# A change to a kernel

A Trainium2 kernel in raw Bass. Each change is traced through the code before it is run; then its result is given, and at the end why.

## The inputs

From the reference program:

~~~python
kernel_name = 'mk_gnn_resnorm_d4_gnn_r8_2c6a7d'
~~~

The reference program's inputs, by name, type and shape:

~~~text
x: float32 [12500, 32]
src: int32 [400000]
dst: int32 [400000]
edge_attr_2: float32 [400000, 2]
edge_attr_3: float32 [400000, 3]
edge_attr_5: float32 [400000, 5]
edge_weight: float32 [400000]
edge_weight1: float32 [400000, 1]
L0_gnn_W: float32 [6, 8, 8]
L1_gnn_weight: float32 [4, 4, 32, 32]
L2_gnn_g: float32 [32, 96]
L2_gnn_mu: float32 [3, 2]
L2_gnn_sigma: float32 [3, 2]
L2_gnn_root: float32 [32, 32]
L2_gnn_bias: float32 [32]
L3_gnn_w1: float32 [1, 64]
L3_gnn_b1: float32 [64]
L3_gnn_w2: float32 [64, 384]
L3_gnn_b2: float32 [384]
~~~

## The kernel

This version passes the check below. Parts that the changes do not touch are left out, as marked.

~~~python
import concourse.bass as bass
from concourse import mybir
from contextlib import ExitStack
import math
F32 = mybir.dt.float32
I32 = mybir.dt.int32
U32 = mybir.dt.uint32
BF16 = mybir.dt.bfloat16
ALU = mybir.AluOpType
ACT = mybir.ActivationFunctionType
AX = mybir.AxisListType
N, E = 12500, 400000
P = 128
TP = E // P
NP, NJ = 125, 100
T = 25
# ... lines 17 to 45 left out
class Count:
    def __init__(self, h):
        self.h, self.n, self.i, self.per, self.first = h, 0, None, 0, 0
    def up(self, by=1):
        self.n += by
        return self.h
    def now(self):
        return self.n if self.i is None else self.i * self.per + self.n
    def enter(self, i, per):
        self.i, self.per, self.first = i, per, self.n
    def leave(self, times):
        assert self.n - self.first == self.per, (self.n - self.first, self.per)
        self.n, self.i = self.first + times * self.per, None
def gnn_kernel(nc, x, src, dst, ea2, ea3, ea5, ew, ew1, W0, W1, G2, MU, SG, ROOT, BIAS, w1, b1, w2, b2, out):
    ctx = ExitStack()
    with ctx:
        ctx.enter_context(nc.allow_non_contiguous_dma(reason="small strided loads of weights and block heads"))
        def sb(name, shape, dt=F32):
            return ctx.enter_context(nc.sbuf_tensor("s_" + name, shape, dt))
# ... lines 65 to 67 left out
        def sem(name):
            if name not in sems:
                sems[name] = ctx.enter_context(nc.semaphore("m_" + name))
            return sems[name]
        scan_d = dram("scan", [E, 32])
        T0_d = dram("t0", [N, 128])
# ... lines 74 to 85 left out
        agg = sb("agg", [P, NJ * 32])
# ... lines 87 to 99 left out
        ident = sb("ident", [P, P])
# ... lines 101 to 111 left out
        w2r = sb("w2r", [P, 384])
# ... lines 113 to 128 left out
        psall = ctx.enter_context(nc.psum_tensor("psall", [P, 4096], F32))
        ps = [psall[:, 512 * i:512 * i + 512] for i in range(8)]
        dv = Count(sem("dv"))
# ... lines 132 to 135 left out
        mk = {}
        barriers = {}
        def barrier(e, name):
# ... lines 139 to 141 left out
            e.sem_inc(idle2 if name == "sync" else idle, 1)
        def held(e):
            e.sem_inc(idle, 1)
# ... lines 145 to 148 left out
        r3 = lambda a: a[0:NP, :].rearrange("p (j c) -> p j c", c=32)
        bj = lambda a: a[0:NP, :].unsqueeze(2).to_broadcast([NP, NJ, 32])
        C5 = NB // P
        cv = Carve()
# ... lines 153 to 166 left out
        cv = Carve()
# ... lines 168 to 180 left out
        iop = ps[7][:, 256:381]
        iob = iop.unsqueeze(1).to_broadcast([P, 5, 125])
        R5s = psall[:, 0:640].rearrange("p (s b) -> p s b", s=5)[:, :, 0:125]
        cv = Carve(4000)
        swa, swi, spos = cv(TP), cv(TP, I32), cv(TP)
        cv = Carve()
# ... lines 187 to 196 left out
        cv = Carve()
# ... lines 198 to 216 left out
        S1.tv = ps[7][:, 0:4 * T]
        S1.cen = ps[7][:, 200:204]
        S1.mr = psall[:, 2048:2048 + 32 * (T + 1)]
        S1.mrv = S1.mr.rearrange("p (f t) -> p f t", f=32)
        QUADS = [(4 * g, 4) for g in range(6)] + [(24, 1)]
        cv = Carve()
# ... lines 223 to 234 left out
        for layer in range(3):
# ... lines 236 to 248 left out
            L.mr = psall[:, 2048:2048 + 32 * (T + 1)]
# ... lines 250 to 253 left out
            L.sit = [a[:, :, 1:T + 1].rearrange("p f t -> p t f") for a in L.siv]
# ... lines 255 to 258 left out
            def ptmp(n, L=L):
# ... lines 260 to 262 left out
                return ps[6][:, o:o + T * n].rearrange("p (t c) -> p t c", t=T)
# ... lines 264 to 273 left out
            elif layer == 2:
# ... lines 275 to 277 left out
        cv = Carve()
        L3 = Layer()
        L3.gb = [cv(T * 32).rearrange("p (t c) -> p t c", t=T) for _ in range(4)]
        L3.idx = [cv(T, U32) for _ in range(4)]
        L3.fr = [cv(T * 9) for _ in range(2)]
        L3.HS = [cv(P * T) for _ in range(2)]
        L3.ds = [cv(P * T) for _ in range(2)]
        L3.sif, L3.sof, L3.mrf = ([cv(32 * (T + 1)) for _ in range(2)] for _ in range(3))
# ... lines 286 to 300 stand in the diff
        def bm2(a, n):
            return a.unsqueeze(2).to_broadcast([P, a.shape[1], n, a.shape[2]])
        def tt(i, k):
            return i * (T * BODY) + k * T
        def after(e):
            e.wait_ge(dv.h, dv.now())
# ... lines 307 to 327 left out
        def vector_setup(e):
# ... lines 329 to 335 left out
            e.tensor_reduce(fef[:, :], q2[:, 0:TP], AX.X, ALU.add).then_inc(dv.up(), 1)
# ... lines 337 to 342 left out
            e.tensor_scalar(dg, ident[:, :], dstf[:, 0:1], None, ALU.mult).then_inc(dv.up(), 1)
# ... lines 344 to 346 left out
            e.tensor_scalar(mfix[:, :], ps[0][:, 0:P], dstf[:, TP - 1:TP], None, ALU.is_equal).then_inc(dv.up(), 1)
# ... lines 348 to 357 left out
            e.tensor_copy(hh[0:NP], ps[1][0:NP, 0:NJ]).then_inc(dv.up(), 1)
# ... lines 359 to 362 left out
            e.tensor_copy(pidf[0:NP, :], ps[2][0:NP, 0:1]).then_inc(dv.up(), 1)
# ... lines 364 to 376 left out
        def vector_ends(e):
# ... lines 378 to 382 left out
            for j in range(NJ):
# ... lines 384 to 387 left out
                e.tensor_reduce(icf[0:NP, j:j + 1], junk[0:NP, 0:BL], AX.X, ALU.add).then_inc(dv.up(), 1)
# ... lines 389 to 421 left out
            e.memset(w2r[64:128, :], 0.0).then_inc(dv.up(), 1)
            after(e)
            wr = w2r[0:65, :].rearrange("h (b u q v) -> h b u q v", b=3, u=8, q=2)
# ... lines 425 to 435 left out
        def vector_split_src(e):
# ... lines 437 to 444 left out
            e.memset(agg[:, 0:1724], 0.0).then_inc(dv.up(), 1)
            after(e)
            e.memset(agg[:, 0:924].rearrange("p (t c) -> p t c", c=33)[:, :, 32:33], -1.0).then_inc(dv.up(), 1)
        def onehot(e, n, sl):
            return e.tensor_tensor(O[sl], h5[:, :, bass.ds(n, 1)].to_broadcast([P, 5, 125]), iob, ALU.is_equal)
        def vector_starts(e):
            e.tensor_copy(hb_.rearrange("p (s b) -> p s b", s=5), R5s).then_inc(dv.up(), 1)
            after(e)
            e.tensor_reduce(tot, hv.rearrange("p s b -> p b s"), AX.X, ALU.add).then_inc(dv.up(), 1)
# ... lines 454 to 478 left out
            for b in range(0, 125, 25):
# ... lines 480 to 484 left out
                e.tensor_reduce(bst[0:NP, 0:27], big.rearrange("p (t b) -> p t b", t=27), AX.X, ALU.add).then_inc(dv.up(), 1)
# ... lines 486 to 492 left out
            e.tensor_scalar(lst[0:NP, 0:1], ps[6][0:NP, 0:1], -1.0, None, ALU.add).then_inc(dv.up(), 1)
            e.tensor_scalar(lst[0:NP, 1:2], ps[6][0:NP, 1:2], 0.0, float(5 * E), ALU.is_equal, ALU.mult).then_inc(dv.up(), 1)
            e.tensor_scalar(gof[0:NP, 3:4], ps[6][0:NP, 1:2], -1.0, ps[6][0:NP, 0:1], ALU.mult, ALU.add).then_inc(dv.up(), 1)
# ... lines 496 to 501 left out
            e.tensor_reduce(mean[0:NP, 0:1], gof[0:NP, 0:3], AX.X, ALU.add).then_inc(dv.up(), 1)
# ... lines 503 to 517 left out
        def vector_chunk1(e, c, i, k):
            s4, s2 = k % 4, k % 2
            n0 = dv.n
            def up(ins, name=None):
                ins.then_inc(dv.up(), 1)
                if name:
                    ST[name] = dv.n - n0
# ... lines 525 to 532 left out
            def outer(t0, t1, name):
                up(e.tensor_tensor(xb[:, t0:t1], so_[:, t0:t1].unsqueeze(2).to_broadcast([P, t1 - t0, 4, 32]),
                                   tv[:, t0:t1].unsqueeze(3).to_broadcast([P, t1 - t0, 4, 32]), ALU.mult), name)
# ... lines 536 to 538 left out
            def rank(q):
# ... lines 540 to 543 left out
                up(e.tensor_reduce(pq[:, 5 * q:5 * q + 5].unsqueeze(2), tm, AX.X, ALU.add))
            def mix(g):
                t0, n = QUADS[g]
                yb = (k + g) % 2
                y = ps[2 + yb][:, 0:128 * n].rearrange("p (t o a) -> p t o a", t=n, a=4)
                w = S1.yw[yb][:, 0:128 * n]
                e.wait_ge(sem("p1_y"), c * 7 + (g + 3))
                up(e.tensor_tensor(w.rearrange("p (t o a) -> p t o a", t=n, a=4), y,
                                   tu[:, t0:t0 + n].unsqueeze(2).to_broadcast([P, n, 32, 4]), ALU.mult), f"mx{g}")
                prev()
                up(e.tensor_reduce(pay[:, t0:t0 + n, 0:32], w.rearrange("p (t o a) -> p t o a", t=n, a=4), AX.X, ALU.add))
# ... lines 555 to 572 left out
            e.wait_ge(sem(f"sc{s4}"), (0 if i is None else i * 400) + (416 if k == 4 else 16))
# ... lines 574 to 597 left out
        def vector_spread(e):
# ... lines 599 to 605 left out
            with e.Fori(0, 31) as i:
# ... lines 607 to 620 left out
        def vector_sums2(e, c, i, k, b):
# ... lines 622 to 626 left out
            for j in range(5):
# ... lines 628 to 630 left out
                e.scalar_tensor_tensor(out=F1.row[s2][:, NJ * t:NJ * t + NJ], in0=so_far, scalar=F1.ms[s2][:, t:t + 1],
                                       in1=ps[(k + b) % 2][:, NJ * j:NJ * j + NJ], op0=ALU.mult, op1=ALU.add).then_inc(dv.up(), 1)
        def vector_chunk2(e, c, i, k):
            i_ = 0 if i is None else i
            vector_rows2(e, i_, k, 0)
            if i is None:
                e.wait_ge(dv.h, v2_rows(0, 0))
                e.sem_inc(dv.up(5), 5)
# ... lines 639 to 643 left out
        def vector_fold(e):
# ... lines 645 to 649 left out
            with e.Fori(0, NC1 // 4) as i:
# ... lines 651 to 653 left out
            e.sem_inc(dv.h, 1)
            vector_sums2(e, NC1 - 1, NC1 // 4 - 1, 4, 4)
            dv.n = v2_sum(NC1 - 1, 4)
        def vector_table2(e):
# ... lines 658 to 662 left out
            for g in range(25):
                for q in range(4):
# ... lines 665 to 667 left out
                    e.tensor_tensor(xrv, xrv, ps[n % 6][0:NP, 96:128], ALU.add).then_inc(dv.up(), 1)
                    mk["t2", n] = dv.n
        def vector_layer0(e, L, i, k):
# ... lines 671 to 677 left out
            S = L.sit[s2]
# ... lines 679 to 715 left out
            e.tensor_reduce(S[:, :, 8:32], w7.rearrange("p m t c -> p t c m"), AX.X, ALU.add).then_inc(dv.up(), 1)
            e.tensor_reduce(S[:, :, 0:8], w4, AX.X, ALU.add).then_inc(dv.up(), 1)
        def vector_directions(e, L, i, k):
# ... lines 719 to 727 left out
            e.tensor_reduce(n2, SQ, AX.X, ALU.add).then_inc(dv.up(), 1)
# ... lines 729 to 758 left out
        def vector_layer2(e, L, i, k):
# ... lines 760 to 772 left out
            e.tensor_reduce(GS, DV, AX.X, ALU.add).then_inc(dv.up(), 1)
            mk[2, "gs", k] = dv.n
            wv = L.work.rearrange("p (q c) -> p q c", c=32)
            e.wait_ge(sem("ac_gs"), i * 5 + k + 1)
            e.wait_ge(sem(f"g2_{s}"), nth3(i, k) * 400)
            e.tensor_tensor(
                wv, g0.rearrange("p t (q c) -> p (t q) c", c=32),
                L.GSP.rearrange("p t (q o) -> p (t q) o", o=1).to_broadcast([P, 3 * T, 32]), ALU.mult).then_inc(dv.up(), 1)
# ... lines 781 to 791 stand in the diff
            f_ = L3.gb[k % 4][:, :, 8:32].rearrange("p t (v j) -> p t v j", v=8)
            return e.tensor_tensor(L3.gp[j].rearrange("p (t c v) -> p t c v", t=T, c=3), f_[:, :, :, j].unsqueeze(2).to_broadcast([P, T, 3, 8]),
                                   frp[k % 2][:, :, :, j:j + 1].to_broadcast([P, T, 3, 8]), ALU.mult)
        def back3(e, k, q):
            Sv = L3.sums[k % 2][:, :, 8:32].rearrange("p t (c u) -> p t c u", c=3)
            return e.tensor_tensor(L3.bp[q].rearrange("p (t u o) -> p t u o", t=T, u=8), Sv[:, :, q].unsqueeze(3).to_broadcast([P, T, 8, 3]),
                                   frp[k % 2][:, :, q].unsqueeze(2).to_broadcast([P, T, 8, 3]), ALU.mult)
        def vector_chunk3(e, c, i, k, first=False, last=False):
            s2, p2 = k % 2, (k - 1) % 2
# ... lines 801 to 817 stand in the diff
                e.tensor_tensor(
                    pr[:, :, 256:512], Rg[:, :, 256:384].unsqueeze(2).to_broadcast([P, n, 2, 128]),
                    L3.GE[s2][:, t0:t0 + n].rearrange("p t a v -> p (t a) v").unsqueeze(2).to_broadcast([P, 2 * n, 8, 16]), ALU.mult).then_inc(dv.up(), 1)
# ... lines 821 to 899 stand in the diff
            for a in range(2):
                e.memset(L3.sof[a], 0.0).then_inc(dv.up(), 1)
                e.memset(L3.mr[a][:, :, 0:1], 0.0).then_inc(dv.up(), 1)
                e.memset(L3.HS[a][64:128], 0.0).then_inc(dv.up(), 1)
                after(e)
                e.memset(L3.HS[a][64:65], 1.0).then_inc(dv.up(), 1)
            after(e)
            barrier(e, "vector")
            e.wait_ge(sem("g3_0"), 400)
# ... lines 909 to 919 stand in the diff
            with e.Fori(0, 30) as i:
                for k in range(1, 5):
                    vector_chunk3(e, i * 4 + k, i, k)
            for k in range(1, 5):
                vector_chunk3(e, 120 + k, 30, k, last=k == 4)
            dv.n = mk["base3"] + 125 * PER3
            n = 0
            for name in BACK3:
                e.wait_ge(dv.h, mk["base3"] + 125 * PER3 + n)
                if AT3[name] - 1 > n:
                    e.sem_inc(dv.h, AT3[name] - 1 - n)
                vector_back3(e, 125, 125, name)
                n = AT3[name]
            dv.n = v3(125, "sc")
        vector_body = {0: vector_layer0, 2: vector_layer2}
        DV_CHUNK = {0: 27, 2: 25}
        def vector_edges(e, layer):
# ... lines 937 to 942 left out
            with e.Fori(0, IT) as i:
# ... lines 944 to 957 left out
        def vector_ends_of(e, layer):
            barrier(e, "vector")
            if layer != 1:
# ... lines 961 to 963 left out
                e.memset(agg[0:NP, :], 0.0).then_inc(dv.up(), 1)
                e.wait_ge(sem(f"pe_tail{layer}"), 1)
                e.wait_ge(sem(f"frow{layer}"), 16)
                e.tensor_tensor(frow[:, :], frow[:, :], ps[7][:, 0:32], ALU.add).then_inc(dv.up(), 1)
# ... lines 968 to 970 left out
            else:
                e.memset(agg[0:NP, :], 0.0).then_inc(dv.up(), 1)
# ... lines 973 to 975 left out
            if layer == 1:
                for r in range(3):
                    e.wait_ge(sem("ld_tail"), 16 * 3)
                    after(e)
                    e.scalar_tensor_tensor(out=agg[0:NP, :], in0=F1.tail[r][0:NP], scalar=cross[0:NP, r:r + 1], in1=agg[0:NP, :], op0=ALU.mult, op1=ALU.add).then_inc(dv.up(), 1)
                after(e)
                e.tensor_tensor(r3(xs), r3(xs), agg[0:NP, :].rearrange("p (c j) -> p j c", c=32), ALU.add).then_inc(dv.up(), 1)
            elif layer == 2:
                e.tensor_tensor(r3(agg), r3(agg), bj(rc), ALU.mult).then_inc(dv.up(), 1)
                after(e)
                e.tensor_tensor(xs[0:NP, :], agg[0:NP, :], xr[0:NP, 0:NJ * 32], ALU.add).then_inc(dv.up(), 1)
            else:
                e.tensor_tensor(xs[0:NP, :], xs[0:NP, :], agg[0:NP, :], ALU.add).then_inc(dv.up(), 1)
            after(e)
            e.tensor_reduce(mean[0:NP, :], r3(xs), AX.X, ALU.add).then_inc(dv.up(), 1)
# ... lines 991 to 993 left out
            e.tensor_tensor(r3(xs), r3(xs), bj(mean), ALU.subtract).then_inc(dv.up(), 1)
# ... lines 995 to 997 left out
            e.tensor_reduce(var[0:NP, :], r3(ta), AX.X, ALU.add).then_inc(dv.up(), 1)
# ... lines 999 to 1004 left out
            e.tensor_tensor(r3(xs), r3(xs), bj(sd), ALU.mult).then_inc(dv.up(), 1)
# ... lines 1006 to 1045 left out
        def scalar_table(e, layer):
            _, st, xT = tb[layer]
            w = 128 if layer == 0 else 96
            for g in range(25):
# ... lines 1050 to 1053 left out
                e.activation(xT[s], ps[6 + s][:, 0:NP], ACT.Copy).then_inc(sem(f"t{layer}_xT"), 1)
                for q in range(4):
# ... lines 1056 to 1059 left out
                    e.activation(st[s][0:NP, w * q:w * q + w], ps[n % 6][0:NP, 0:w], ACT.Copy).then_inc(sem(f"t{layer}_out"), 1)
        def scalar_chunk1(e, c, i, k):
            i_ = 0 if i is None else i
            s4, s2 = k % 4, k % 2
            e.wait_ge(sem(f"sc{s4}"), (0 if i is None else i * 400) + (416 if k == 4 else 16))
            e.activation(S1.pay[s4].rearrange("p (t c) -> p t c", c=33)[:, :, 32:33], lo[:, bass.ds(c * T, T)].unsqueeze(2), ACT.Copy).then_inc(sem("p1_lo"), 1)
            e.wait_ge(sem(f"inj1_{s4}"), nth4(i_, k) * 16)
            e.wait_ge(dv.h, v1(c - 1, "scan"))
            e.activation(S1.siv[s2][:, :, 1:T + 1].rearrange("p f t -> p t f"), S1.inj[s4].rearrange("p (t f) -> p t f", t=T), ACT.Copy)
            e.activation(S1.mrv[:, :, 1:T + 1], mask[:, bass.ds(c * T, T)].unsqueeze(1).to_broadcast([P, 32, T]), ACT.Copy).then_inc(sem("p1_si"), 1)
# ... lines 1070 to 1073 left out
            for d, o_ in ((1, S1.tv), (0, S1.tu)):
                e.activation(o_.rearrange("p (t m) -> p t m", t=T), te[:, :, d], ACT.Relu, scale=-1.0 / H3C, bias=ones[:, 0:1]).then_inc(sem("p1_b"), 1)
            for g, (t0, n) in enumerate(QUADS):
# ... lines 1077 to 1079 left out
                e.activation(S1.xT[xb][:, 0:128 * n], ps[6][:, 0:128 * n], ACT.Copy).then_inc(sem("p1_x"), 1)
        def scalar_spread(e):
            e.sem_inc(sem("p1_b"), 2)
            e.sem_inc(sem("p1_si"), 4)
            e.sem_inc(sem("p1_x"), 1)
            barrier(e, "scalar")
            e.wait_ge(sem("ld_wt1"), 64)
            e.activation(S1.wt.rearrange("p (o a) -> p o a", a=4), S1.wl.rearrange("p (a o) -> p o a", a=4), ACT.Copy).then_inc(sem("p1_w"), 1)
            scalar_chunk1(e, 0, None, 0)
            with e.Fori(0, 31) as i:
                for k in range(1, 5):
                    scalar_chunk1(e, i * 4 + k, i, k)
        def scalar_chunk2(e, c, i, k):
            s2 = k % 2
            e.wait_ge(dv.h, v2_sum(c - 2, 4))
            e.activation(F1.ms[s2], xr[:, bass.ds(c * T, T)], ACT.Copy).then_inc(sem("q_m"), 1)
            if i is not None:
                scalar_store2(e, c - 1, k - 1)
        def scalar_store2(e, c, k):
            e.wait_ge(dv.h, v2_sum(c, 4))
            e.sem_inc(idle2, 1)
            e.dma_start(fold_d.rearrange("(p t) n -> p (t n)", p=P)[:, bass.ds(c * (T * NJ), T * NJ)] if not isinstance(c, int) else
                        fold_d.rearrange("(p t) n -> p (t n)", p=P)[:, c * (T * NJ):(c + 1) * (T * NJ)], F1.row[k % 2]).then_inc(sem(f"rowd1_{k % 2}"), 16)
        def scalar_fold(e):
            for a in range(2):
                e.sem_inc(sem(f"rowd1_{a}"), 16)
            barrier(e, "scalar")
            scalar_chunk2(e, 0, None, 0)
            with e.Fori(0, NC1 // 4) as i:
# ... lines 1109 to 1112 left out
            e.wait_ge(sem("rowd1_1"), 16 * (NC1 // 2 + 1))
        def scalar_layer2(e, L, i, k):
            per = mk[2, "per"]
            e.wait_ge(dv.h, i * per + mk[2, "n2", k])
            e.activation(L.n2, L.n2, ACT.Sqrt).then_inc(sem("ac_n2"), 1)
            e.wait_ge(dv.h, i * per + mk[2, "gs", k])
            e.activation(L.GSP, L.GS, ACT.Exp, scale=-0.5).then_inc(sem("ac_gs"), 1)
# ... lines 1120 to 1141 stand in the diff
            e.wait_ge(sem(f"rowd3_{p2}"), nth2(i, k - 1) * 16)
            e.activation(L3.row[p2].rearrange("p (t f) -> p t f", t=T), L3.so[p2][:, :, 1:T + 1].rearrange("p f t -> p t f"), ACT.Copy).then_inc(sem("rowc3"), 1)
            e.wait_ge(sem("rowc3"), c + 2)
            at = (c - 1) * (T * 32)
            e.dma_start(scan_d.rearrange("(p t) f -> p (t f)", p=P)[:, at:at + T * 32] if isinstance(c, int) else
                        scan_d.rearrange("(p t) f -> p (t f)", p=P)[:, bass.ds(at, T * 32)], L3.row[p2]).then_inc(sem(f"rowd3_{p2}"), 16)
        def scalar_chunk3(e, c, i, k, first=False, last=False):
            if not first:
                scalar_part3(e, c, k)
# ... lines 1151 to 1172 stand in the diff
                    scalar_chunk3(e, i * 4 + k, i, k)
# ... lines 1174 to 1179 stand in the diff
        def scalar_edges(e, layer):
            L = layers[layer]
            barrier(e, "scalar")
            per = mk[layer, "per"]
            e.sem_inc(sem(f"rowc{layer}"), 2)
            for k in range(2):
                e.sem_inc(sem(f"rowd{layer}_{k}"), 16)
            with e.Fori(0, IT) as i:
                for k in range(BODY):
                    s2 = k % 2
                    e.wait_ge(dv.h, i * per + mk[layer, "scan", k - 1] if k else (i - 1) * per + mk[layer, "scan", BODY - 1])
                    e.activation(L.mrv[:, :, 1:T + 1], mask[:, bass.ds(tt(i, k), T)].unsqueeze(1).to_broadcast([P, 32, T]), ACT.Copy).then_inc(sem(f"am{layer}"), 1)
# ... lines 1192 to 1195 left out
                    e.activation(L.row[s2].rearrange("p (t f) -> p t f", t=T), L.sov[s2][:, :, 1:T + 1].rearrange("p f t -> p t f"), ACT.Copy).then_inc(sem(f"rowc{layer}"), 1)
# ... lines 1197 to 1227 left out
        def tensor_setup(e):
            e.wait_ge(dv.h, mk["dg"])
            e.matmul(ps[0][:, 0:P], ones[:, :], dg, start=True, stop=True).then_inc(sem("pe_setup"), 1)
            e.wait_ge(dv.h, mk["heads"])
            for c in range(C5):
                m = e.matmul(ps[1][0:NP, 0:NJ], ohh[:, c], ohl[:, c], start=c == 0, stop=c == C5 - 1)
            m.then_inc(sem("pe_setup"), 1)
            e.wait_ge(dv.h, mk["hcum"])
            e.matmul(ps[2][0:NP, 0:1], tri[0:NP, 0:NP], hcum[0:NP, NJ - 1:NJ], start=True, stop=True).then_inc(sem("pe_setup"), 1)
        def tensor_table(e, layer):
            wt, _, xT = tb[layer]
            e.wait_ge(sem(f"ld_wt{layer}"), 16 * 3)
            for g in range(25):
# ... lines 1241 to 1243 left out
                e.transpose(ps[6 + s][:, 0:NP], xs[0:NP, 128 * g:128 * g + 128], ident[0:NP, 0:NP]).then_inc(sem(f"t{layer}_tr"), 1)
                e.wait_ge(sem(f"t{layer}_xT"), g + 1)
                for q in range(4):
# ... lines 1247 to 1252 left out
                    e.matmul(ps[n % 6][0:NP, 0:128], xT[s][32 * q:32 * q + 32], wt[32 * q:32 * q + 32], start=True, stop=True).then_inc(sem(f"t{layer}_mm"), 1)
        def both(e, lhsT, rhs, start):
            e.matmul(R5s[:, 0:4], lhsT, rhs[:, 0:4], start=start, stop=True, skip_group_check=True)
            return e.matmul(R5s[:, 4], lhsT, rhs[:, 4], start=start, stop=True, skip_group_check=True)
        def tensor_starts(e):
# ... lines 1258 to 1260 left out
            e.matmul(ps[6][0:125, 0:1], cum[0:1, :], ones[0:1, 0:1], start=True, stop=True).then_inc(sem("pe_til"), 1)
            e.matmul(ps[6][0:125, 1:2], tls[0:1, :], ones[0:1, 0:1], start=True, stop=True).then_inc(sem("pe_til"), 1)
        def tensor_chunk1(e, c, k):
            def turn(g):
                t0, n = QUADS[g]
                e.wait_ge(dv.h, v1(c, "oA" if t0 < 12 else "oB"))
                e.wait_ge(sem("p1_x"), c * 7 + (g + 1))
                for t in range(n):
                    m = e.transpose(ps[6][:, 128 * t:128 * t + 128], S1.xb[:, 128 * (t0 + t):128 * (t0 + t) + 128], ident[:, :])
                m.then_inc(sem("p1_t"), 1)
            def weigh(g):
                t0, n = QUADS[g]
# ... lines 1273 to 1275 left out
                for t in range(n):
                    m = e.matmul(ps[2 + yb][:, 128 * t:128 * t + 128], S1.xT[yb][:, 128 * t:128 * t + 128], S1.wt, start=True, stop=True)
# ... lines 1278 to 1297 left out
        def tensor_spread(e):
            e.sem_inc(sem("p1_t"), 7)
            e.sem_inc(sem("p1_y"), 2)
# ... lines 1301 to 1303 left out
            with e.Fori(0, 31) as i:
# ... lines 1305 to 1310 left out
        def tensor_chunk2(e, c, k):
            s2 = k % 2
            for b in range(5):
                e.wait_ge(dv.h, v2_rows(c, b))
                for j in range(5):
                    for g in range(4):
                        m = e.matmul(ps[(k + b) % 2][32 * g:32 * g + 32, NJ * j:NJ * j + NJ], F1.rowv[s2][:, g, 5 * b + j, 0:32],
                                     F1.OHv[(k + b) % 2][:, g, j], start=True, stop=True)
                m.then_inc(sem("q_y"), 1)
        def tensor_fold(e):
            e.sem_inc(sem("q_y"), 10)
            barrier(e, "tensor")
            tensor_chunk2(e, 0, 0)
# ... lines 1324 to 1343 stand in the diff
                both(e, ones[0:1, :], zr[0:1].rearrange("p (a b) -> p a b", a=5)[:, :, 0:125], True).then_inc(sem("cnt_pe"), 5)
            barrier(e, "tensor")
            if layer == 0:
                with e.Fori(0, IT) as i:
                    for k in range(BODY):
                        tensor_layer0(e, L, i, k)
        def tensor_ends_of(e, layer):
            barrier(e, "tensor")
            if layer != 1:
                e.wait_ge(dv.h, mk[layer, "tails"])
                e.matmul(ps[7][:, 0:32], mfix[:, :], tails[:, :], start=True, stop=True).then_inc(sem(f"pe_tail{layer}"), 1)
# ... lines 1355 to 1378 left out
        def gpsimd_setup(e):
# ... lines 1380 to 1383 left out
            e.memset(ident[:, :], 0.0).then_inc(sem("po_setup"), 1)
            e.wait_ge(sem("po_setup"), 5)
            e.affine_select(out=ident[:, :], in_=ident[:, :], compare_op=ALU.not_equal, fill=1.0,
# ... lines 1387 to 1396 left out
        def gpsimd_chunk1(e, c, i, k):
# ... lines 1398 to 1402 left out
            for t in range(T):
                e.indirect_dma_start(
                    pay_d, bass.IndirectOffsetOnAxis(ap=S1.adr[s4][:, t:t + 1], axis=0), S1.pay[s4][:, 33 * t:33 * t + 33], None).then_inc(sem(f"sc{s4}"), 16)
        def gpsimd_spread(e):
            for s in range(4):
                e.indirect_dma_start(
                    S1.pay[s][:, 0:32], None, scan_d, bass.IndirectOffsetOnAxis(ap=fe[:, 0:1], axis=0)).then_inc(sem(f"sc{s}"), 16)
            barrier(e, "gpsimd")
            gpsimd_chunk1(e, 0, None, 0)
            with e.Fori(0, 31) as i:
                for k in range(1, 5):
                    gpsimd_chunk1(e, i * 4 + k, i, k)
            for s in range(4):
                e.wait_ge(sem(f"sc{s}"), (32 if s == 0 else 31) * 400 + 16)
            held(e)
        def gpsimd_chunk3(e, c, i, k):
# ... lines 1419 to 1421 left out
            e.wait_ge(dv.h, v3(c - 4, "mA0"))
# ... lines 1423 to 1426 left out
        def gpsimd_edges3(e):
            barrier(e, "gpsimd")
            gpsimd_chunk3(e, 0, 0, 0)
            with e.Fori(0, 31) as i:
                for k in range(1, 5):
                    gpsimd_chunk3(e, i * 4 + k, i, k)
        def gpsimd_edges(e, layer):
            L = layers[layer]
            barrier(e, "gpsimd")
            with e.Fori(0, IT) as i:
# ... lines 1437 to 1447 left out
        def gpsimd_ends_of(e, layer):
# ... lines 1449 to 1458 left out
            if layer == 1:
                for f in range(32):
                    e.indirect_dma_start(
                        agg[0:NP, NJ * f:NJ * f + NJ], None, fold_d,
                        bass.IndirectOffsetOnAxis(ap=endb[0:NP, f:f + 1], axis=0), bounds_check=P * Q1 - 1, oob_is_err=False).then_inc(sem("ng1"), 16)
                return
            for j in range(NJ):
                e.indirect_dma_start(
                    agg[0:NP, 32 * j:32 * j + 32], None, scan_d,
# ... lines 1468 to 1534 left out
        def sync_chunk1(e, c, k):
            s4 = k % 4
            e.wait_ge(sem("p1_si"), c + 1)
            e.sem_inc(idle2, 1)
            e.dma_start(S1.inj[s4], inj_d[0:E, :].rearrange("(p t) f -> p (t f)", p=P)[:, bass.ds(c * (32 * T), 32 * T)]).then_inc(sem(f"inj1_{s4}"), 16)
            e.wait_ge(dv.h, v1(c - 4, "tent"))
            e.sem_inc(idle2, 1)
            e.dma_start(S1.at[s4], ea2.rearrange("(p t) d -> p (t d)", p=P)[:, bass.ds(c * (2 * T), 2 * T)]).then_inc(sem(f"at1_{s4}"), 16)
        def sync_spread(e):
# ... lines 1544 to 1547 left out
            with e.Fori(0, 31) as i:
# ... lines 1549 to 1551 left out
        def sync_chunk2(e, c, k):
            s2 = k % 2
            e.wait_ge(sem("q_y"), c * 5 + 5)
            e.sem_inc(idle2, 1)
            e.dma_start(F1.rows[s2].rearrange("p (g w) -> p g w", g=4),
                        pay_d.rearrange("(p g q) c -> p g (q c)", p=P, g=4)[:, :, bass.ds(c * (33 * T), 33 * T)]).then_inc(sem(f"ro1_{s2}"), 16)
        def sync_fold(e):
            barrier(e, "sync")
            sync_chunk2(e, 0, 0)
            with e.Fori(0, NC1 // 4) as i:
                for k in range(1, 5):
                    sync_chunk2(e, i * 4 + k, k)
        def sync_rows3(e, c, i, k):
            s = k % 4
            e.wait_ge(dv.h, v3(c - 4, "mA0"))
            e.sem_inc(idle2, 1)
# ... lines 1568 to 1572 left out
        def sync_edges3(e):
# ... lines 1574 to 1577 left out
            with e.Fori(0, 31) as i:
                for k in range(1, 5):
# ... lines 1580 to 1582 left out
                    e.sem_inc(idle2, 1)
                    e.wait_ge(sem("ac_h"), c)
                    e.sem_inc(idle2, 1)
# ... lines 1586 to 1588 left out
        def sync_edges(e, layer):
            L = layers[layer]
            barrier(e, "sync")
            if layer == 2:
                for k in range(3):
                    e.sem_inc(sem(f"yst{k}"), 16)
            with e.Fori(0, IT) as i:
                for k in range(BODY):
# ... lines 1597 to 1600 left out
                    e.sem_inc(idle2, 1)
                    e.dma_start(L.idx[s].bitcast(I32), src_v[:, bass.ds(tt(i, k), T)]).then_inc(sem(f"ix{layer}_{s}"), 16)
                    if layer == 0:
                        for o, w_, a_ in ((0, 1, ew1), (1, 3, ea3), (4, 5, ea5)):
                            e.dma_start(L.at[s][:, o * T:(o + w_) * T], a_.rearrange("(p t) d -> p (t d)", p=P)[:, bass.ds(tt(i, k) * w_, T * w_)]).then_inc(sem(f"at0_{s}"), 16)
                        e.dma_start(pay_d.rearrange("(p t) c -> p (t c)", p=P)[:, bass.ds(i * 4356 + k * 858, 924 if k == 4 else 858)], agg[:, 0:924 if k == 4 else 858]).then_inc(sem("fill_p"), 16)
                        e.dma_start(inj_d[0:E, :].rearrange("(p t) f -> p (t f)", p=P)[:, bass.ds(tt(i, k) * 32, 800)], agg[:, 924:1724]).then_inc(sem("fill_z"), 16)
                    elif layer == 2:
                        e.dma_start(L.at[s], ea2.rearrange("(p t) d -> p (t d)", p=P)[:, bass.ds(tt(i, k) * 2, T * 2)]).then_inc(sem(f"at2_{s}"), 16)
                        e.wait_ge(dv.h, (i - ago) * per + mk[2, "Rn", b_])
                        e.sem_inc(idle2, 1)
                        e.dma_start(L.dirs[s], ea3.rearrange("(p t) d -> p (t d)", p=P)[:, bass.ds(tt(i, k) * 3, T * 3)]).then_inc(sem(f"dr2_{s}"), 16)
                    if layer == 2:
                        e.wait_ge(dv.h, i * per + mk[2, "Y", k])
                        e.sem_inc(idle2, 1)
# ... lines 1616 to 1619 left out
            if layer == 2:
                e.dma_start(Y_d[:, TP * 9:(TP + T) * 9], L.YS[1]).then_inc(sem("yst1"), 16)
                for k, last in ((0, 3), (1, 4), (2, 2)):
                    e.wait_ge(sem(f"yst{k}"), nth3(IT - 1, last) * 16 + (32 if k == 1 else 16))
# ... lines 1624 to 1698 left out
~~~

## The check

Each version is built for the chip and then run in the instruction-level simulator with its race detector on. The run must end, and the outputs must be finite and agree with the reference within bounds. A version can fail by a data race, a semaphore race, a deadlock, NaN or inf, wrong values, a read of memory that it has not written, or a refusal by the build. The simulator fills memory that was never written with NaN and refuses most reads of bytes that still belong to an earlier tile.

## Change 1, to the kernel above

~~~diff
--- before.py
+++ after.py
@@ -286,15 +286,19 @@
         L3.si, L3.so, L3.mr = ([a.rearrange("p (f t) -> p f t", f=32) for a in b] for b in (L3.sif, L3.sof, L3.mrf))
         L3.sit = [a[:, :, 1:T + 1].rearrange("p f t -> p t f") for a in L3.si]
         L3.row = [cv(32 * T) for _ in range(2)]
-        L3.prod = [cv(3 * 512).rearrange("p (t c) -> p t c", t=3) for _ in range(3)]
+        L3.prod = [cv(3 * 512).rearrange("p (t c) -> p t c", t=3) for _ in range(2)]
+        L3.prodP = agg[:, 0:3072].rearrange("p (t c) -> p t c", t=6)
         L3.sums = [cv(T * 32).rearrange("p (t c) -> p t c", t=T) for _ in range(2)]
         L3.G = [cv(T * 16).rearrange("p (t c) -> p t c", t=T) for _ in range(2)]
         L3.GE = [cv(T * 32).rearrange("p (t a c) -> p t a c", t=T, a=2) for _ in range(2)]
         L3.gp = [cv(T * 24) for _ in range(3)]
         L3.bp = [ta[:, T * 24 * a:T * 24 * (a + 1)] for a in range(3)]
-        L3.gv = L3.gp[1].rearrange("p (t c v) -> p t c v", t=T, c=3)
-        GROUPS = [(3 * g, 3) for g in range(8)] + [(24, 1)]
-        BANK = [3 * (g % 2) for g in range(8)] + [6]
+        GROUPS = [(5 * (g // 2) + 3 * (g % 2), 3 - g % 2) for g in range(10)]
+        BANK = [3 * (g % 2) for g in range(10)]
+        ONPE = (0, 2)
+        ONDVE = [g for g in range(10) if g not in ONPE]
+        L3.rot = psall[:, 2560:2560 + T * 24]
+        L3.vs = ps[6][:, 96:288]
         frp = [ps[7][:, 225 * a:225 * a + 225].rearrange("p (t c j) -> p t c j", t=T, c=3) for a in range(2)]
         def b3(a, n):
             return a.unsqueeze(3).to_broadcast([P, a.shape[1], a.shape[2], n])
@@ -781,11 +785,11 @@
             mk[2, "g", k] = dv.n
             after(e)
             e.tensor_reduce(L.sit[s2], L.work.rearrange("p (t q c) -> p t c q", t=T, q=3), AX.X, ALU.add).then_inc(dv.up(), 1)
-        ORDER = ("mA0 mB0 mA1 mB1 r0 bk0 mA2 mB2 r1 bk1 mA3 mB3 r2 bk2 ba mA4 mB4 r3 ca bs mA5 mB5 r4 sc al0 al1 "
-                 "mA6 mB6 r5 al2 aa mA7 mB7 r6 ag mA8 mB8 r7 r8").split()
+        ORDER = ("mA0 mB0 mA1 mB1 bk0 mA2 mB2 r1 bk1 mA3 mB3 bk2 mA4 mB4 r3 mA5 mB5 r4 al0 mA6 mB6 r5 ca sc al1 "
+                 "mA7 mB7 r6 al2 mA8 mB8 r7 mA9 mB9 r8 r9").split()
         PER3 = len(ORDER)
         AT3 = {name: n + 1 for n, name in enumerate(ORDER)}
-        BACK3, NEXT3 = ("bk0", "bk1", "bk2", "ba", "ca", "bs", "sc"), ("al0", "al1", "al2", "aa", "ag")
+        BACK3 = ("bk0", "bk1", "bk2", "ca", "sc")
         def v3(c, name):
             return c * PER3 + (mk["base3"] + AT3[name])
         def along3(e, k, j):
@@ -801,17 +805,22 @@
             R = psall[:, :].rearrange("p (b c) -> p b c", c=512)
             done = lambda name: e.wait_ge(dv.h, v3(c, name))
             done_before = lambda name: e.wait_ge(dv.h, v3(c - 1, name))
-            def skip(names):
-                done_before(ORDER[-1]) if names[0] == ORDER[0] else done(ORDER[AT3[names[0]] - 2])
-                e.sem_inc(dv.up(len(names)), len(names))
+            def skip(name):
+                done(ORDER[AT3[name] - 2])
+                e.sem_inc(dv.up(1), 1)
+            def prod(g):
+                return L3.prodP[:, 3 * ONPE.index(g):3 * ONPE.index(g) + 3] if g in ONPE else L3.prod[ONDVE.index(g) % 2][:, 0:GROUPS[g][1]]
             def mul(g):
                 t0, n = GROUPS[g]
                 Rg = R[:, BANK[g]:BANK[g] + n]
-                pr = L3.prod[g % 3][:, 0:n]
+                pr = prod(g)
                 if g == 0:
                     e.wait_ge(sem("ac_G"), c + 1)
-                e.wait_ge(sem("pe_r"), c * 25 + (t0 + n + 50))
-                done(f"r{g - 3}") if g > 2 else done_before(f"r{g + 6}")
+                    e.wait_ge(sem("pe_v"), c + 1)
+                e.wait_ge(sem("pe_r"), c * 10 + (g + 21))
+                if g in ONDVE:
+                    m = ONDVE.index(g)
+                    done(f"r{ONDVE[m - 2]}") if m > 1 else done_before(f"r{ONDVE[m + 6]}")
                 e.tensor_tensor(
                     pr[:, :, 0:256].rearrange("p t (b v) -> p t b v", v=16), Rg[:, :, 0:256].rearrange("p t (b v) -> p t b v", v=16),
                     L3.G[s2][:, t0:t0 + n].unsqueeze(2).to_broadcast([P, n, 16, 16]), ALU.mult).then_inc(dv.up(), 1)
@@ -821,79 +830,64 @@
             def red(g):
                 t0, n = GROUPS[g]
                 done(f"mB{g}")
-                if g == 0:
-                    e.wait_ge(sem("ac_0"), c)
+                if g == ONDVE[0]:
+                    e.wait_ge(sem("ac_B"), c + 1)
                 e.tensor_reduce(L3.sums[s2][:, t0:t0 + n].rearrange("p t c -> p (t c)"),
-                                L3.prod[g % 3][:, 0:n].rearrange("p t (b v) -> p (t b) v", v=16), AX.X, ALU.add).then_inc(dv.up(), 1)
+                                prod(g).rearrange("p t (b v) -> p (t b) v", v=16), AX.X, ALU.add).then_inc(dv.up(), 1)
             def along(j):
+                if last:
+                    skip(f"al{j}")
+                    return
                 if j == 0:
                     e.wait_ge(sem(f"g3_{(k + 1) % 4}"), nth4(i, k + 1) * 400)
                     e.wait_ge(sem("ac_M"), c + 2)
-                    done_before("ag")
+                    e.wait_ge(sem("pe_a"), c + 1)
                 along3(e, k + 1, j).then_inc(dv.up(), 1)
-            if first:
-                back_ = lambda *names: skip(names)
-            else:
-                back_ = lambda *names: [vector_back3(e, c, k, n) for n in names]
+            def back(name):
+                if first:
+                    skip(name)
+                else:
+                    vector_back3(e, c, k, name)
             mul(0)
             mul(1)
-            red(0)
-            back_("bk0")
+            back("bk0")
             mul(2)
             red(1)
-            back_("bk1")
+            back("bk1")
             mul(3)
-            red(2)
-            back_("bk2", "ba")
+            back("bk2")
             mul(4)
             red(3)
-            back_("ca", "bs")
             mul(5)
             red(4)
-            back_("sc")
-            if last:
-                skip(("al0", "al1"))
-            else:
-                along(0)
-                along(1)
+            along(0)
             mul(6)
             red(5)
-            if last:
-                skip(("al2", "aa"))
-            else:
-                along(2)
-                done("al1")
-                e.tensor_tensor(L3.gp[0], L3.gp[0], L3.gp[1], ALU.add).then_inc(dv.up(), 1)
+            back("ca")
+            back("sc")
+            along(1)
             mul(7)
             red(6)
-            if last:
-                skip(("ag",))
-            else:
-                done("aa")
-                e.wait_ge(sem("ac_G"), c + 1)
-                e.tensor_tensor(L3.gv, L3.gp[0].rearrange("p (t c v) -> p t c v", t=T, c=3),
-                                L3.gp[2].rearrange("p (t c v) -> p t c v", t=T, c=3), ALU.add).then_inc(dv.up(), 1)
+            along(2)
             mul(8)
             red(7)
+            mul(9)
             red(8)
+            red(9)
         def vector_back3(e, c, k, name):
             s2, p2 = k % 2, (k - 1) % 2
             if name in ("bk0", "bk1", "bk2"):
                 if name == "bk0":
-                    e.wait_ge(dv.h, v3(c - 1, "r8"))
+                    e.wait_ge(dv.h, v3(c - 1, "r9"))
+                    e.wait_ge(sem("ac_V"), c + 1)
+                    e.wait_ge(sem("pe_b"), c + 1)
                 back3(e, k - 1, int(name[2])).then_inc(dv.up(), 1)
-            elif name == "ba":
-                e.wait_ge(dv.h, v3(c, "bk1"))
-                e.tensor_tensor(L3.bp[0], L3.bp[0], L3.bp[1], ALU.add).then_inc(dv.up(), 1)
             elif name == "ca":
+                e.wait_ge(dv.h, v3(c - 1, "sc"))
                 e.tensor_copy(L3.si[p2][:, :, 0:1], L3.so[s2][:, :, T:T + 1]).then_inc(dv.up(), 1)
-            elif name == "bs":
-                e.wait_ge(dv.h, v3(c, "ba"))
-                bp = [a.rearrange("p (t u o) -> p t u o", t=T, u=8) for a in L3.bp]
-                e.tensor_tensor(L3.sit[p2][:, :, 8:32].rearrange("p t (u o) -> p t u o", u=8), bp[0], bp[2], ALU.add).then_inc(dv.up(), 1)
             else:
-                e.wait_ge(dv.h, v3(c, "bs"))
-                e.wait_ge(sem("ac_0"), c)
+                e.wait_ge(dv.h, v3(c, "ca"))
+                e.wait_ge(sem("ac_B"), c + 2)
                 e.wait_ge(sem("rowc3"), c)
                 e.tensor_tensor_scan(L3.sof[p2], L3.mrf[p2], L3.sif[p2], 0.0, ALU.mult, ALU.add).then_inc(dv.up(), 1)
         def vector_edges3(e):
@@ -909,11 +903,6 @@
             e.wait_ge(sem("ac_M"), 1)
             for j in range(3):
                 along3(e, 0, j).then_inc(dv.up(), 1)
-            after(e)
-            e.tensor_tensor(L3.gp[0], L3.gp[0], L3.gp[1], ALU.add).then_inc(dv.up(), 1)
-            after(e)
-            e.tensor_tensor(L3.gv, L3.gp[0].rearrange("p (t c v) -> p t c v", t=T, c=3),
-                            L3.gp[2].rearrange("p (t c v) -> p t c v", t=T, c=3), ALU.add).then_inc(dv.up(), 1)
             mk["base3"] = dv.n
             vector_chunk3(e, 0, 0, 0, first=True)
             assert dv.n == mk["base3"] + PER3
@@ -1120,22 +1109,32 @@
         def scalar_hidden3(e, i, k, c):
             s2 = k % 2
             e.wait_ge(sem(f"ds3_{s2}"), nth2(i, k) * 16)
-            e.wait_ge(sem("pe_r"), c * 25 + 25)
+            e.wait_ge(sem("pe_r"), c * 10 + 10)
             e.activation(L3.HS[s2][0:64], L3.ds[s2][0:64], ACT.Relu, scale=w1c[:, 0:1], bias=w1c[:, 1:2]).then_inc(sem("ac_h"), 1)
         def scalar_frames3(e, i, k):
             s2 = k % 2
             e.wait_ge(sem(f"fr3_{s2}"), nth2(i, k) * 16)
             e.activation(ps[7][:, 225 * s2:225 * s2 + 225], L3.fr[s2], ACT.Copy).then_inc(sem("ac_M"), 1)
-        def scalar_split3(e, k):
+        def scalar_split3(e, c, k):
             G, GE = L3.G[k % 2], L3.GE[k % 2]
+            gv = L3.rot.rearrange("p (t c v) -> p t c v", t=T, c=3)
+            e.wait_ge(sem("pe_a"), c + 1)
             e.activation(G[:, :, 0:8], L3.gb[k % 4][:, :, 0:8], ACT.Copy)
-            e.activation(G[:, :, 8:16], L3.gv[:, :, 0], ACT.Copy)
-            e.activation(GE[:, :, 0, 0:8], L3.gv[:, :, 2], ACT.Copy, scale=-1.0)
-            e.activation(GE[:, :, 1, 0:8], L3.gv[:, :, 1], ACT.Copy)
-            e.activation(GE[:, :, :, 8:16], L3.gv[:, :, 1:3], ACT.Copy).then_inc(sem("ac_G"), 1)
+            e.activation(G[:, :, 8:16], gv[:, :, 0], ACT.Copy)
+            e.activation(GE[:, :, 0, 0:8], gv[:, :, 2], ACT.Copy, scale=-1.0)
+            e.activation(GE[:, :, 1, 0:8], gv[:, :, 1], ACT.Copy)
+            e.activation(GE[:, :, :, 8:16], gv[:, :, 1:3], ACT.Copy).then_inc(sem("ac_G"), 1)
         def scalar_part3(e, c, k):
-            e.wait_ge(dv.h, v3(c - 1, "r8"))
-            e.activation(L3.sit[(k - 1) % 2][:, :, 0:8], L3.sums[(k - 1) % 2][:, :, 0:8], ACT.Copy).then_inc(sem("ac_0"), 1)
+            e.wait_ge(dv.h, v3(c - 1, "r9"))
+            e.wait_ge(sem("ac_V"), c + 1)
+            e.activation(L3.sit[(k - 1) % 2][:, :, 0:8], L3.sums[(k - 1) % 2][:, :, 0:8], ACT.Copy)
+        def scalar_vectors3(e, c, k):
+            e.wait_ge(sem("pe_b"), c + 2)
+            e.activation(L3.sit[(k - 1) % 2][:, :, 8:32], L3.rot.rearrange("p (t f) -> p t f", t=T), ACT.Copy).then_inc(sem("ac_B"), 1)
+        def scalar_sums3(e, c, k):
+            e.wait_ge(sem("pe_v"), c + 2)
+            e.activation(L3.sums[k % 2][:, 0:10].rearrange("p (a b) c -> p a (b c)", a=2)[:, :, 0:96],
+                         L3.vs.rearrange("p (a w) -> p a w", a=2), ACT.Copy).then_inc(sem("ac_V"), 1)
         def scalar_row3(e, c, i, k):
             p2 = (k - 1) % 2
             e.wait_ge(dv.h, v3(c, "sc"))
@@ -1151,22 +1150,26 @@
             e.activation(L3.mr[k % 2][:, :, 1:T + 1], mask[:, bass.ds(c * T, T)].unsqueeze(1).to_broadcast([P, 32, T]), ACT.Copy)
             if not last:
                 scalar_hidden3(e, i, k + 1, c + 1)
+            if not first:
+                scalar_vectors3(e, c, k)
+            if not last:
                 e.wait_ge(dv.h, v3(c, "bk2"))
                 scalar_frames3(e, i, k + 1)
             if not first:
                 scalar_row3(e, c, i, k)
+            scalar_sums3(e, c, k)
             if not last:
-                e.wait_ge(dv.h, v3(c, "ag"))
-                scalar_split3(e, k + 1)
+                scalar_split3(e, c + 1, k + 1)
         def scalar_edges3(e):
             barrier(e, "scalar")
             e.sem_inc(sem("rowc3"), 2)
+            e.sem_inc(sem("ac_B"), 2)
+            e.sem_inc(sem("ac_V"), 1)
             for a in range(2):
                 e.sem_inc(sem(f"rowd3_{a}"), 16)
             scalar_frames3(e, 0, 0)
             scalar_hidden3(e, 0, 0, 0)
-            e.wait_ge(dv.h, mk["base3"])
-            scalar_split3(e, 0)
+            scalar_split3(e, 0, 0)
             scalar_chunk3(e, 0, 0, 0, first=True)
             with e.Fori(0, 30) as i:
                 for k in range(1, 5):
@@ -1174,6 +1177,7 @@
             for k in range(1, 5):
                 scalar_chunk3(e, 120 + k, 30, k, last=k == 4)
             scalar_part3(e, 125, 125)
+            scalar_vectors3(e, 125, 125)
             scalar_row3(e, 125, 31, 1)
             e.wait_ge(sem("rowd3_0"), 16 * (63 + 1))
             e.wait_ge(sem("rowd3_1"), 16 * (62 + 1))
@@ -1324,20 +1328,81 @@
             with e.Fori(0, NC1 // 4) as i:
                 for k in range(1, 5):
                     tensor_chunk2(e, i * 4 + k, k)
-        def tensor_chunk3(e, c, k):
-            e.wait_ge(sem("ac_h"), c + 1)
+        def tensor_turn3(e, buf, j, name):
+            for a, b in ((0, 512), (512, T * 24)):
+                m = e.matmul(L3.rot[:, a:b], ident[:, :], buf[j][:, a:b], start=j == 0, stop=j == 2, skip_group_check=True)
+            if j == 2:
+                m.then_inc(sem(name), 1)
+        def tensor_chunk3(e, c, k, first=False, last=False):
             hv_ = L3.HS[k % 2].rearrange("h (p t) -> h p t", p=P)
-            for g, (t0, n) in enumerate(GROUPS):
-                e.wait_ge(dv.h, v3(c - 1, "mB8") if g == 8 else v3(c, f"mB{g - 2}") if g > 1 else v3(c - 1, f"mB{g + 6}"))
+            def radial(g):
+                t0, n = GROUPS[g]
+                if g == 0:
+                    e.wait_ge(sem("ac_h"), c + 1)
+                e.wait_ge(dv.h, v3(c, f"mB{g - 2}") if g > 1 else v3(c - 1, f"mB{g + 8}"))
                 for t in range(n):
-                    e.matmul(ps[BANK[g] + t][:, 0:384], hv_[:, :, t0 + t], w2r[:, :], start=True, stop=True).then_inc(sem("pe_r"), 1)
+                    m = e.matmul(ps[BANK[g] + t][:, 0:384], hv_[:, :, t0 + t], w2r[:, :], start=True, stop=True)
+                m.then_inc(sem("pe_r"), 1)
+            def back(q):
+                if first:
+                    return
+                if q == 0:
+                    e.wait_ge(sem("ac_G"), c + 1)
+                e.wait_ge(dv.h, v3(c, f"bk{q}"))
+                tensor_turn3(e, L3.bp, q, "pe_b")
+            def along(j):
+                if last:
+                    return
+                if j == 0:
+                    e.wait_ge(sem("ac_B"), c + 2)
+                e.wait_ge(dv.h, v3(c, f"al{j}"))
+                tensor_turn3(e, L3.gp, j, "pe_a")
+            def over_v(part):
+                if part == 0:
+                    e.wait_ge(dv.h, v3(c, "mB2"))
+                    e.wait_ge(sem("ac_V"), c + 1)
+                for v in range(4 * part, 4 * part + 4):
+                    m = e.matmul(L3.vs.rearrange("p (t b) -> p t b", t=6), ident[:, :], L3.prodP.rearrange("p t (b v) -> p t b v", v=16)[:, :, :, v],
+                                 start=v == 0, stop=v == 15, skip_group_check=True)
+                if part == 3:
+                    m.then_inc(sem("pe_v"), 1)
+            radial(0)
+            radial(1)
+            radial(2)
+            back(0)
+            radial(3)
+            radial(4)
+            back(1)
+            radial(5)
+            back(2)
+            over_v(0)
+            radial(6)
+            over_v(1)
+            radial(7)
+            along(0)
+            over_v(2)
+            radial(8)
+            along(1)
+            over_v(3)
+            radial(9)
+            along(2)
         def tensor_edges3(e):
-            e.sem_inc(sem("pe_r"), 50)
+            e.sem_inc(sem("pe_r"), 20)
+            e.sem_inc(sem("pe_b"), 2)
+            e.sem_inc(sem("pe_v"), 1)
             barrier(e, "tensor")
-            tensor_chunk3(e, 0, 0)
-            with e.Fori(0, 31) as i:
+            for j in range(3):
+                e.wait_ge(dv.h, mk["base3"] - 2 + j)
+                tensor_turn3(e, L3.gp, j, "pe_a")
+            tensor_chunk3(e, 0, 0, first=True)
+            with e.Fori(0, 30) as i:
                 for k in range(1, 5):
                     tensor_chunk3(e, i * 4 + k, k)
+            for k in range(1, 5):
+                tensor_chunk3(e, 120 + k, k, last=k == 4)
+            for q in range(3):
+                e.wait_ge(dv.h, v3(125, f"bk{q}"))
+                tensor_turn3(e, L3.bp, q, "pe_b")
         def tensor_edges(e, layer):
             L = layers[layer]
             if layer == 0:
~~~

### Trace

1. Hunks in order.
- Setup: `L3.prod` shrinks from 3 to 2 buffers. `L3.prodP` aliases `agg[:, 0:3072]`. There are ten groups on banks 0-2 (even g) and 3-4 (odd g). `L3.rot` is `psall[:, 2560:3160]` and `L3.vs` is `ps[6][:, 96:288]`.
- ORDER/BACK3: `ba`, `bs`, `aa`, `ag`, `r0` and `r2` go; `mA9`, `mB9` and `r9` come.
- vector_chunk3/back3: the sums of gp and bp leave the vector engine; waits on `pe_v`, `pe_a`, `pe_b`, `ac_B` and `ac_V` arrive.
- vector_edges3: the prologue adds are removed.
- scalar: `scalar_split3` reads `L3.rot`; `scalar_vectors3` and `scalar_sums3` are new; `ac_0` is gone.
- tensor: identity matmuls accumulate gp and bp into `rot`, and 16 slices of `prodP` into `vs`.

2. Groups. g=0 gives (0,3), g=1 (3,2), g=2 (5,3), g=9 (23,2), so t runs 0 to 24 with no gap. Banks 0-2 and 3-4 alternate. `pe_r` now counts one per group, starting at 20. `mul(g)` waits `c * 10 + (g + 21)`, so g=0 at c=0 waits 21, the first increment. `scalar_hidden3` for chunk c+1 waits 10c+20, which is every radial through chunk c-1, the last user of that HS half. These counts close.

3. DVE order against ORDER. The calls give mA0 mB0 mA1 mB1 bk0 mA2 mB2 r1 bk1 mA3 mB3 bk2 mA4 mB4 r3 mA5 mB5 r4 al0 mA6 mB6 r5 ca sc al1 mA7 mB7 r6 al2 mA8 mB8 r7 mA9 mB9 r8 r9, which matches. ONDVE is [1,3,4,5,6,7,8,9]. For m=0 the wait is `done_before("r8")` and for m=1 `r9`, the previous users of the two product buffers. Good.

4. Could the engines wait in a circle? Chunk c: PE `back(2)` needs bk2, which DVE issues after mul(3). `pe_b` then reaches c+2 (seeded 2, no increment at chunk 0, one per chunk from 1). ACT `scalar_vectors3` raises `ac_B` to c+2. DVE `sc` waits `ac_B` c+2; at c=0 `sc` is skipped and the seed of 2 serves PE. PE `along(0)` waits the same `ac_B` and al0; al0 waits `pe_a` c+1, given by the previous chunk or the prologue. `pe_v` reaches c+2 after `over_v(3)`, and ACT `sums3` follows the row, which needs `sc`. Nothing `sc` needs comes after `sums3` of the same chunk. No cycle appears.

5. Buffers reused. `mul(0)` waits `pe_v` c+1, so PE has finished reading `prodP`; `mul(2)` follows on the same engine. `red(1)` waits `ac_B` c+1, after ACT's read of the old `sums`. bk0 waits `pe_b` c+1, so PE has read the old bp. Each PE read waits `bk{q}`, `al{j}` or `mB2`. Is `agg` in use elsewhere in this phase? The printed lines clear it in `vector_ends_of` and use it in other phases; uses in omitted lines are not visible. `mul` writes all of `prodP` on 128 partitions before `over_v` reads it.

6. The new PSUM addresses. A bank is 512 fp32. `rot` starts at 2560 = 5·512, so its first 512 columns are bank 5 and `rot[:, 512:600]` is 3072..3159, columns 0..87 of bank 6. `vs` is columns 96..287 of bank 6. Each matmul stays within one bank: 512, 88 and 6·32=192 columns. The two accumulators therefore share bank 6, on all four quadrants.

7. Are the two accumulation groups in bank 6 ever open together? The PE program order in `tensor_chunk3` ends: `back(2)`, `over_v(0)`, `radial(6)`, `over_v(1)`, `radial(7)`, `along(0)`, `over_v(2)`, `radial(8)`, `along(1)`, `over_v(3)`, `radial(9)`, `along(2)`. The vs group opens at `start=v == 0` in `over_v(0)` and ends at v=15 in `over_v(3)`. `along(0)` calls `tensor_turn3(e, L3.gp, 0, "pe_a")`, whose second matmul writes `rot[:, 512:600]` with `start=j == 0`, true. So a start lands in bank 6 after v=7 and before v=8.

8. What that does. The Trainium skill's PSUM page states that a `first_mm` matmul clears the written bits, not the data, of the whole 2 KiB bank on the quadrants it writes, and that a later matmul without it overwrites where the bit is clear. By hand, chunk 0: v=0 overwrites vs, v=1..7 add, giving the sum of v 0..7. `along(0)` clears the bits of all 512 columns of bank 6 and sets only columns 0..87. v=8 (`start=False`) meets clear bits on columns 96..287 and overwrites. v=9..15 add. `vs` ends as the sum over v=8..15, half the terms.

9. Does anything restore the lost half? `scalar_sums3` copies `L3.vs` into `sums[:, 0:10]`, tokens 0..2 and 5..7 (96 of each 160 columns). Those are exactly groups 0 and 2, whose `red` was removed. No other line writes those tokens. They feed `sit` and `back3`, then the scan and the output. This happens in every chunk 0..123; only chunk 124, with `last=True`, skips `along`. `skip_group_check=True` silences the check of groups, so no refusal is to be expected there. The values stay finite.

10. The reverse question: does a vs start spoil `rot`? `over_v(0)` starts after `back(2)` has closed its group, and clearing bits leaves data alone. `along(1)` and `along(2)` find the bits of columns 0..87 set by `along(0)`, since `over_v(2)` and `over_v(3)` carry no start. `rot` sums correctly.

11. Engines in bank 6 together. `over_v(3)` raises `pe_v`; ACT's `sums3` reads bank 6 while PE may issue `along(2)` into columns 0..87 of it; `al2` does not wait `ac_V`. Likewise `vectors3` reads `rot` in bank 6 after `pe_b`, while `over_v(0)` waits only `mB2` and `ac_V` c+1. The columns are disjoint, but the PSUM page counts two engines on one bank and quadrant as a collision whatever the columns. It is a possible fault that depends on timing, and on whether the detector works by bank or by bytes.

12. Other operands. ACT and DVE read fp32 from PSUM, and PE reads `ident` and SBUF only. `prodP` sliced at stride 16 is a legal free-dimension pattern. The layer-3 `cv` carve shrinks by 1536 words per partition.

13. Weighing. The lost half of `vs` follows from PE program order alone, on every schedule and in 124 of 125 chunks. The bank overlap of step 11 needs simultaneous access, and a bank-level detector could report it first. The forecast is finite outputs that disagree with the reference, because `along(0)` starts a group in bank 6 amid the `over_v` accumulation; a bank conflict is the second possibility.

Verdict before the run: it gives wrong values (chance of passing: 10 in 100).

### Result

The version failed with a data race.

~~~text
PsumBankConflict: PSUM bank conflict (core 0): PE WRITE(psall) and the earlier Activation READ(psall) both use PSUM bank 6, partitions 0-31, and nothing orders them: the earlier instruction is Activation instruction #2965 and engine PE is only synchronized with Activation instructions through #2964.
Prior Instruction I-6388 : ACT Activation wait:S[m_pe_v]>=2 out=[dt.float32@s_arena_set+26214:[[34700, 128], [160, 2], [1, 96]]] in=[dt.float32@psall_set+3168:[[4096, 128], [1, 192]], 0, 1, 0] func=ActivationFunctionType.Copy  update:S[m_ac_V]++1
Current Instruction I-8930 :  PE Matmult out=[dt.float32@psall_set+3072:[[4096, 128], [1, 88]]] in=[dt.float32@s_arena_set+31926:[[34700, 128], [1, 88]], dt.float32@s_ident_set:[[128, 128], [1, 128]]] start_tensor_calc=False stop_tensor_calc=True tile_size=(128, 128) tile_position=(0, 0)  update:S[m_pe_a]++1
~~~

## Trying a fix

Step 11 found it: Activation I-6388, reading 192 columns at 3168, is `scalar_sums3`; PE I-8930, writing 88 columns at 3072, is `along(2)`. A repair can order `along` after `ac_V`, `over_v` after `ac_B`, and, for steps 7 and 8, finish `over_v(3)` before `along(0)`.

~~~diff
--- before.py
+++ after.py
@@ -1355,5 +1355,5 @@
                     return
                 if j == 0:
-                    e.wait_ge(sem("ac_B"), c + 2)
+                    e.wait_ge(sem("ac_V"), c + 2)
                 e.wait_ge(dv.h, v3(c, f"al{j}"))
                 tensor_turn3(e, L3.gp, j, "pe_a")
@@ -1361,4 +1361,5 @@
                 if part == 0:
                     e.wait_ge(dv.h, v3(c, "mB2"))
+                    e.wait_ge(sem("ac_B"), c + 2)
                     e.wait_ge(sem("ac_V"), c + 1)
                 for v in range(4 * part, 4 * part + 4):
@@ -1380,10 +1381,10 @@
             over_v(1)
             radial(7)
-            along(0)
             over_v(2)
             radial(8)
-            along(1)
             over_v(3)
             radial(9)
+            along(0)
+            along(1)
             along(2)
         def tensor_edges3(e):
~~~

Every PE write to bank 6 now follows Activation's last read there, and the `vs` group closes before `along(0)` clears bits. The new risk is a deadlock: `ac_V` at c + 2 needs `sc`, which needs only radials up to 6, all issued earlier; `ac_B` needs `pe_b`, raised before `over_v(0)`. The counts close at chunk 0 and at 125. Left-out uses of `agg` remain a smaller doubt, so a pass is likely. Chance of passing: 83 in 100.

The patched version passed the check.

The run confirms that the patched waits and order pass; no hunk was tested alone, and the patched version was not run on a chip. The patch cures the fault: the ACT reads of bank 6 and the PE writes after them are ordered by waits, not hidden. It gives up placing `along(0)` and `along(1)` among the radial groups; they now follow `radial(9)`. The try said that `sc` needs only radials up to 6. `sc` also waits `ac_B`, which needs `back(2)`, and `ac_V` at c + 2 also needs `pe_v` from `over_v(3)`; PE issues all of these before `along(0)`, so no circle follows. The printed lines show no other unordered pair in bank 6.

## Why change 1 failed

The message names the bank, the partitions and the missing order, and the Trainium skill's PSUM page gives the rule: two engines in one bank and quadrant at once raise `PSUM_COLLISION` even at disjoint columns, and reads can be wrong. A run on trn2 would raise that error, and the ACT read could return wrong data, whenever the two overlap.

Before the change, the printed layer-3 chunk code used bank 6 for group 8 alone, written by PE and read by DVE, with `pe_r` and `mB8` ordering the two.

The trace in hindsight. Step 11 found the exact pair, saying "`al2` does not wait `ac_V`". It then called it "a possible fault that depends on timing", and step 13 said it "needs simultaneous access". That holds for a collision on a chip, but not for the check: it looks for accesses that nothing orders, and missing order can be read from the waits alone. The pair stands in chunk 0, while a wrong value shows only when the outputs are compared at the end, so the race is reported first, not the wrong values that step 13 forecast.

Step 11 also left open whether the detector works by bank or by bytes; the PSUM page's rule is by bank and quadrant. Its other pair, `over_v(0)` against `scalar_vectors3`, also had no ordering wait; the patched version adds `ac_B` there.

Steps 7 to 9 named a second fault: `along(0)` clears bits amid the `over_v` sum. By the PSUM page it is real, but no run reached its values. The patched version does not have it, since all four `over_v` parts now precede `along(0)`.

To carry over. When two PSUM accumulators share a bank and a quadrant, list for each reader of one the PE writes to the other before and after it, and find the wait, or the chain of waits through other engines, that orders them. Where there is none, the pair is a race under the detector from the first chunk in which the pair occurs, ahead of any wrong sum seen only in the outputs.
